# A change to a kernel

A Trainium2 kernel in raw Bass. Each change is traced through the code before it is run; then its result is given, and at the end why.

## The inputs

From the reference program:

~~~python
kernel_name = 'mk_decoder_postln_d1_seqx_r8_07e46f'
~~~

The reference program's inputs, by name, type and shape:

~~~text
x: float32 [4, 256, 256]
ctx_1024: float32 [4, 256, 128]
L0_attn_w_qkv: float32 [6144, 256]
L0_attn_w_o: float32 [256, 2048]
L0_xattn_Wq: float32 [128, 128]
L0_xattn_bq: float32 [128]
L0_xattn_Wk: float32 [128, 128]
L0_xattn_bk: float32 [128]
L0_ffn_weight: float32 [256, 256]
L0_ffn_gate_w: float32 [8, 256]
L0_ffn_A_w: float32 [8, 16, 256]
L0_ffn_B_w: float32 [8, 256, 16]
~~~

## The kernel

This version passes the check below. Parts that the changes do not touch are left out, as marked.

~~~python
from contextlib import ExitStack
import concourse.bass as bass
from concourse import mybir
F32 = mybir.dt.float32
F32R = mybir.dt.float32r
ALU = mybir.AluOpType
ACT = mybir.ActivationFunctionType
AX = mybir.AxisListType
P = 128
BATCH, SEQ, DM = 4, 256, 256
HEADS, HD, WINDOW = 16, 128, 64
CTX = 128
EXPERTS, RANK = 8, 16
LORA_ALPHA = 16.0
EPS = 1e-5
SCALE = float(HD) ** -0.5
TOK = BATCH * SEQ
KT = DM // P
TILES = TOK // P
GROUPS = HEADS // 2
SLOTS = 4
HALVES = BATCH // 2
PASS = GROUPS * 2 // SLOTS
UNITS = HALVES * PASS * SLOTS
LAST_IT = HALVES * PASS - 1
PAIR = 2 * SEQ
S0 = SEQ // 2
S1 = SEQ - WINDOW
SW = S0 + S1
FW = DM + EXPERTS + EXPERTS * RANK
PIECE = 512
QK_H0, QK_H1, WV, WO = range(4)
LOADED = 16
def build(nc, x_nat, x_T, ctx_T, w_qk, w_v, w_o, cross_wT, ffn_T, lora_bT,
          rope_cos, rope_sin, score_mask, identity, below, out):
    ctx = ExitStack()
    with ctx:
        def sb(name, shape, dt=F32):
            return ctx.enter_context(nc.sbuf_tensor(name, shape, dt))
        def bank(name):
            return ctx.enter_context(nc.psum_tensor(name, [P, 512], F32))
        def sem(name):
            return ctx.enter_context(nc.semaphore(name))
# ... lines 44 to 89 left out
        before = sb("before", [P, TILES, EXPERTS, 2, EXPERTS])
# ... lines 91 to 99 left out
        def x1_T(part):
            i, n = part
            return energy[:, i // 2 % 2, :, i % 2 * P:(i % 2 + n) * P]
        def x2_T(part):
            i, n = part
            return energy[:, 2 + i // 2 % 2, :, i % 2 * P:(i % 2 + n) * P]
        def ff(part):
            i, n = part
            return ff_sb[:, i // 2 % 2, i % 2:i % 2 + n, :]
        def lora_t(part):
            i, n = part
            return lora[:, 0, i // 2 % 2, i % 2 * P:(i % 2 + n) * P].rearrange("p (m n) -> p m n", n=P)
        def lora_tT(part):
            i, n = part
            return lora[:, 1, i // 2 % 2, i % 2 * P:(i % 2 + n) * P]
        def rows(part):
            i, n = part
            return acc[:, i:i + n, :]
        def residual_in_bank(part):
            return part[0] >= 4
        def end(part):
            return part[0] + part[1]
# ... lines 122 to 134 left out
        ctx_in = [sem(f"ctx_in{i}") for i in range(2)]
        xT_in, tab_in, ffn_in = (sem(n) for n in ("xT_in", "tab_in", "ffn_in"))
        piece_in = [sem(f"piece_in{i}") for i in range(4)]
        hi_done = [sem(f"hi_done{i}") for i in range(4)]
# ... lines 139 to 147 left out
        q_scaled, k_scaled, q_rotated, k_rotated = (
            sem(n) for n in ("q_scaled", "k_scaled", "q_rotated", "k_rotated"))
        scores_ready, masked_done, exp_done, rinv_done, probs_done = (
            sem(n) for n in ("scores_ready", "masked_done", "exp_done", "rinv_done", "probs_done"))
        t_ready, t_copied, o_ready = sem("t_ready"), sem("t_copied"), sem("o_ready")
        head_hi_done, head_done = sem("head_hi_done"), sem("head_done")
# ... lines 154 to 157 left out
        ln_rstd = [sem(f"ln_rstd{i}") for i in range(3)]
        x1_done, x1T_ready, x1T_copied = sem("x1_done"), sem("x1T_ready"), sem("x1T_copied")
        xm_ready, x2_summed, x2_done, x2T_ready, x2T_copied = (
            sem(n) for n in ("xm_ready", "x2_summed", "x2_done", "x2T_ready", "x2T_copied"))
        ff_ready, ff_copied, base_done, lmax_done, lexp_done, gate_step, lora_done = (
            sem(n) for n in ("ff_ready", "ff_copied", "base_done", "lmax_done", "lexp_done", "gate_step",
                             "lora_done"))
        lT_ready, lT_copied, f_ready, x3_summed, x3_done = (
            sem(n) for n in ("lT_ready", "lT_copied", "f_ready", "x3_summed", "x3_done"))
        out_done = sem("out_done")
        loop_half = [0]
        def back(it, slot, n):
            turns, slot = divmod(slot - n, SLOTS)
            return (it + turns if turns else it), slot
        def present(it, slot, n):
            return not isinstance(it, int) or 0 <= SLOTS * it + slot - n < UNITS
        def first(it):
            return isinstance(it, int) and it == 0
        def half_of(it):
            return it // PASS if isinstance(it, int) else loop_half[0]
        def group_of(it, slot):
            return it * 2 + (slot // 2 - GROUPS * half_of(it))
        def wait(eng, semaphore, it, slot, each, plus):
            value = it * (each * SLOTS) + (each * slot + plus)
            if not isinstance(value, int) or value > 0:
                eng.wait_ge(semaphore, value)
        def wait_piece(eng, semaphore, it, slot, each=1):
            eng.wait_ge(semaphore, it * (2 * each) + each * (slot // 2 + 1))
        def all_steps(eng, step):
            for slot in range(SLOTS):
                step(0, slot)
            loop_half[0] = 0
            with eng.Fori(1, PASS) as it:
                for slot in range(SLOTS):
                    step(it, slot)
            for slot in range(SLOTS):
                step(PASS, slot)
            loop_half[0] = 1
            with eng.Fori(PASS + 1, 2 * PASS - 1) as it:
                for slot in range(SLOTS):
                    step(it, slot)
            for slot in range(SLOTS):
                step(LAST_IT, slot)
        B0, B1 = (0, 2), (2, 2)
        T4, T5, T6, T7 = ((i, 1) for i in range(4, TILES))
        def first_of_second_half(it, slot):
            return isinstance(it, int) and it == PASS and slot == 0
        def last(it, slot, n):
            return isinstance(it, int) and it == LAST_IT and slot == n
        def staged(piece):
            if piece == WV:
                return stage[:, piece, :].rearrange("p (k n) -> p k n", k=KT)
            return stage[:, piece, :]
# ... lines 211 to 218 left out
        def _(sp):
# ... lines 220 to 228 left out
            load(QK_H0, 0, 0)
            sp.dma_start(cosT[:, :], rope_cos).then_inc(tab_in, 16)
            sp.dma_start(sinT[:, :], rope_sin).then_inc(tab_in, 16)
            load(QK_H1, 0, 0)
            load(WV, 0, 0)
            sp.dma_start(mask[:, :], score_mask).then_inc(tab_in, 16)
            sp.dma_start(ident[:, :], identity).then_inc(tab_in, 16)
            load(WO, 0, 0)
            sp.dma_start(acc[:, :, :], x_nat).then_inc(y_added, LOADED)
# ... lines 238 to 259 left out
            load(QK_H1, 2 * GROUPS - 1, GROUPS - 1)
            for part in (B0, B1, T4, T5, T6, T7):
                sp.wait_ge(x3_done, end(part))
                sp.dma_start(out[:, part[0]:end(part), :], rows(part)).then_inc(out_done, 16)
            sp.wait_ge(out_done, 16 * 6)
        @block.tensor
        def _(pe):
            def three_passes(dst, w, x, first, last):
                for n, (a, b) in enumerate(((0, 0), (0, 1), (1, 0))):
                    mm = pe.matmul(dst, w[a], x[b], start=first and n == 0, stop=last and n == 2)
                return mm
# ... lines 271 to 277 left out
            def q_project(it, slot):
                wait_piece(pe, lo_done[slot % 2], it, slot)
                wait(pe, q_scaled, it, slot, 1, 0)
                project(bank_q, 0, it, slot).then_inc(q_ready, 1)
            def k_project(it, slot):
                wait(pe, k_scaled, it, slot, 1, 0)
                project(bank_k, 1, it, slot).then_inc(k_ready, 1)
            def v_project(it, slot):
                if half_of(it) == 0:
                    wait_piece(pe, lo_done[WV], it, slot)
                if first(it):
                    wait(pe, v_copied, it, slot, 1, 0)
                else:
                    wait(pe, y_added, it, slot, 1, LOADED - 3)
                for m in range(2):
                    tok = half_of(it) * PAIR + (slot % 2) * SEQ + m * P
                    for k in range(KT):
                        rhs = [v[:, k, bass.ds(group_of(it, slot) * (2 * HD), 2 * HD)] for v in (v_hi, v_lo)]
                        mm = three_passes(bank_vy[:, m * 2 * HD:(m + 1) * 2 * HD],
                                          (x_hi[:, k, tok:tok + P], x_lo[:, k, tok:tok + P]),
                                          rhs, k == 0, k == KT - 1)
                mm.then_inc(v_ready, 1)
            def scores(it, slot):
                wait(pe, q_rotated, it, slot, 1, 1)
                wait(pe, k_rotated, it, slot, 1, 1)
                q, k = qr[:, slot % 2, :], kr[:, slot % 2, :]
                for b in range(2):
                    wait(pe, masked_done, it, slot, 2, b - 1)
                    o = b * SEQ
                    pe.matmul(bank_s[b][:, 0:S0], q[:, o:o + P], k[:, o:o + P], start=True, stop=True)
                    pe.matmul(bank_s[b][:, S0:SW], q[:, o + P:o + SEQ], k[:, o + WINDOW:o + SEQ],
                              start=True, stop=True).then_inc(scores_ready, 1)
            def transposes(it, slot):
                for b in range(2):
                    wait(pe, probs_done, it, slot, 2, b + 1)
                    wait(pe, t_copied, it, slot, 2, b - 1)
                    t, p = bank_t[b], probs[:, b, :]
                    pe.transpose(t[:, 0:P], p[:, 0:P], ident[:, :])
                    pe.transpose(t[:, P:P + WINDOW], p[0:WINDOW, P:2 * P], ident[0:WINDOW, 0:WINDOW])
                    pe.transpose(t[:, P + WINDOW:SW], p[:, 2 * P:3 * P], ident[:, :]).then_inc(t_ready, 1)
            def attend(it, slot):
                pair, j = divmod(slot, 2)
                wait(pe, head_done, it, slot, 1, 0)
                for b in range(2):
                    wait(pe, v_copied, it, 2 * pair, 1, b + 1)
                    wait(pe, t_copied, it, slot, 2, b + 1)
                    o = b * SEQ
                    v = vals[:, pair, b, :, j * HD:(j + 1) * HD]
                    pe.matmul(bank_o[:, o:o + P + WINDOW], v[:, 0, :], probs_T[:, b, 0:P + WINDOW],
                              start=True, stop=False, skip_group_check=True)
                    pe.matmul(bank_o[:, o + P:o + SEQ], v[:, 1, :], probs_T[:, b, P + WINDOW:SW],
                              start=False, stop=True, skip_group_check=True).then_inc(o_ready, 1)
            def add_residual(part, bank, stop):
                return pe.matmul(bank[:, 0:DM], ident[:, :], acc[:, part[0], :], start=False, stop=stop)
            def last_out_project(part):
                i = part[0]
                pe.wait_ge(head_done, UNITS)
                c = (i - 4) * P
                for j in range(2):
                    o = ((GROUPS - 1) * 2 + j) * DM
                    mm = three_passes(bank_y[i][:, 0:DM],
                                      (head_hi[:, 2 + j, c:c + P], head_lo[:, 2 + j, c:c + P]),
                                      [w[:, o:o + DM] for w in (o_hi, o_lo)], j == 0, False)
                pe.wait_ge(y_added, LOADED + UNITS - 5 + i // 2)
                add_residual(part, bank_y[i], True).then_inc(last_y_ready, 1)
            def out_project(it, slot):
                pair, b = divmod(slot, 2)
                if half_of(it) == 0:
                    wait_piece(pe, lo_done[WO], it, slot)
                wait(pe, head_done, it, 2 * pair, 1, 2)
                if present(it, slot, -3):
                    wait(pe, v_copied, *back(it, slot, -3), 1, 1)
                else:
                    wait(pe, y_added, it, slot, 1, LOADED)
                for m in range(2):
                    c = b * SEQ + m * P
                    for j in range(2):
                        rhs = [w[:, bass.ds(group_of(it, slot) * (2 * DM) + j * DM, DM)] for w in (o_hi, o_lo)]
                        mm = three_passes(bank_vy[:, m * DM:(m + 1) * DM],
                                          (head_hi[:, 2 * pair + j, c:c + P], head_lo[:, 2 * pair + j, c:c + P]),
                                          rhs, j == 0, j == 1)
                mm.then_inc(y_ready, 1)
            def step(it, slot):
                if last(it, slot, 2):
                    pe.wait_ge(x2_summed, end(B0))
                if first_of_second_half(it, slot):
                    pe.wait_ge(x_split, 2)
                q_project(it, slot)
                if last(it, slot, 2):
                    x2_transposes(B0)
                k_project(it, slot)
                if last(it, slot, 2):
                    pe.wait_ge(masked_done, 2 * (UNITS - 3))
                    feed_forward(B0)
                if first(it) and slot == 0:
                    cross_energy()
                if first(it) and slot == 1:
                    cross_transposes()
                if present(it, slot, 1):
                    v_project(*back(it, slot, 1))
                if last(it, slot, 1):
                    pe.wait_ge(x1T_copied, end(B0))
                if last(it, slot, 2):
                    pe.wait_ge(x2T_copied, end(B0))
                if last(it, slot, 3):
                    pe.wait_ge(x1T_copied, end(B1))
                    pe.wait_ge(lT_copied, end(B0))
                if present(it, slot, 2):
                    transposes(*back(it, slot, 2))
                if first(it) and slot == 1:
                    pe.wait_ge(mix_copied, BATCH)
                if last(it, slot, 2):
                    pe.wait_ge(ff_copied, end(B0))
                if present(it, slot, 1):
                    scores(*back(it, slot, 1))
                if last(it, slot, 1):
                    pe.wait_ge(q_scaled, UNITS - 2)
                    cross_mix(B0)
                if last(it, slot, 3):
                    pe.wait_ge(q_scaled, UNITS)
                    lora_add(B0)
                if present(it, slot, 2):
                    attend(*back(it, slot, 2))
                if present(it, slot, 4):
                    out_project(*back(it, slot, 4))
                if last(it, slot, 0):
                    x1_transposes(B0)
                if last(it, slot, 2):
                    x1_transposes(B1)
                    lora_transposes(B0)
            def cross_project():
                for n in range(4):
                    pe.wait_ge(ctx_in[n // 2], (32, 16)[n // 2])
                    w, o = (xq_w, xk_w)[n % 2], (n // 2) * PAIR
                    pe.matmul(proj_bank[n][:, :], w[:, :], ctx_sb[:, o:o + PAIR],
                              start=True, stop=True).then_inc(xproj_ready, 1)
            def cross_energy():
                pe.wait_ge(xproj_copied, 4)
                for b in range(BATCH):
                    for m in range(2):
                        o = b * SEQ
                        mm = pe.matmul(proj_bank[b][:, m * SEQ:(m + 1) * SEQ],
                                       xq_sb[:, o + m * P:o + (m + 1) * P], xk_sb[:, o:o + SEQ],
                                       start=True, stop=True)
                    mm.then_inc(energy_ready, 1)
            def cross_transposes():
                for b in range(BATCH):
                    pe.wait_ge(energy_done, b + 1)
                    for k in range(2):
                        for m in range(2):
                            c = k * SEQ + m * P
                            mm = pe.transpose(proj_bank[b][:, c:c + P], energy[:, b, m, k * P:(k + 1) * P],
                                              ident[:, :])
                    mm.then_inc(mix_ready, 1)
            def transpose_part(part, dst):
                i, n = part
                for k in range(KT):
                    for m in range(n):
                        c = (k * n + m) * P
                        mm = pe.transpose(dst[:, c:c + P], acc[:, i + m, k * P:(k + 1) * P], ident[:, :])
                return mm
            def x1_transposes(part):
                pe.wait_ge(x1_done, end(part))
                transpose_part(part, bank_x1T[part[0]]).then_inc(x1T_ready, part[1])
            def cross_mix(part):
                i, n = part
                pe.wait_ge(x1T_copied, end(part))
                for m in range(n):
                    for k in range(KT):
                        mm = pe.matmul(bank_xm[i][:, m * SEQ:(m + 1) * SEQ], x1_T(part)[:, k, m * P:(m + 1) * P],
                                       mix_T[:, i // 2, k, :], start=(k == 0),
                                       stop=(k == KT - 1 and not residual_in_bank(part)))
                if residual_in_bank(part):
                    mm = add_residual(part, bank_xm[i], True)
                mm.then_inc(xm_ready, n)
            def x2_transposes(part):
                pe.wait_ge(x2_done, end(part))
                transpose_part(part, bank_x2T[part[0]]).then_inc(x2T_ready, part[1])
            def feed_forward(part):
                i, n = part
                pe.wait_ge(x2T_copied, end(part))
                if part == B0:
                    pe.wait_ge(ffn_in, 48)
                for m in range(n):
                    for k in range(KT):
                        mm = pe.matmul(bank_ff[i][m][:, 0:FW], x2_T(part)[:, k, m * P:(m + 1) * P],
                                       ffn_w[:, k, :], start=(k == 0), stop=(k == KT - 1))
                    mm.then_inc(ff_ready, 1)
            def last_gates(part):
                pe.wait_ge(x2T_copied, end(part))
                for k in range(KT):
                    mm = pe.matmul(bank_x2T[part[0]][:, DM:FW], x2_T(part)[:, k, :], ffn_w[:, k, DM:FW],
                                   start=(k == 0), stop=(k == KT - 1))
                mm.then_inc(ff_ready, 1)
            def last_dense(part):
                for k in range(KT):
                    pe.matmul(bank_f[part[0]][:, 0:DM], x2_T(part)[:, k, :], ffn_w[:, k, 0:DM],
                              start=(k == 0), stop=False)
                add_residual(part, bank_f[part[0]], False)
            def lora_transposes(part):
                i, n = part
                pe.wait_ge(lora_done, end(part))
                for m in range(n):
                    mm = pe.transpose(bank_lT[i][:, m * P:(m + 1) * P], lora_t(part)[:, m, :], ident[:, :])
                mm.then_inc(lT_ready, n)
            def lora_add(part):
                i, n = part
                pe.wait_ge(lT_copied, end(part))
                for m in range(n):
                    mm = pe.matmul(bank_f[i][:, m * DM:(m + 1) * DM], lora_tT(part)[:, m * P:(m + 1) * P],
                                   lora_b[:, :], start=not residual_in_bank(part), stop=True)
                mm.then_inc(f_ready, n)
            cross_project()
            pe.wait_ge(x_split, 1)
            pe.wait_ge(tab_in, 64)
            all_steps(pe, step)
            scores(LAST_IT, 3)
            pe.wait_ge(x3_summed, end(B0))
            cross_mix(B1)
            transposes(LAST_IT, 2)
            v_project(LAST_IT, 3)
            attend(LAST_IT, 2)
            out_project(LAST_IT, 0)
            pe.wait_ge(k_scaled, UNITS)
            x2_transposes(B1)
            transposes(LAST_IT, 3)
            pe.wait_ge(masked_done, 2 * UNITS)
            feed_forward(B1)
            attend(LAST_IT, 3)
            out_project(LAST_IT, 1)
            last_out_project(T4)
            pe.wait_ge(ff_copied, end(B1))
            last_out_project(T5)
            lora_transposes(B1)
            last_out_project(T6)
            lora_add(B1)
            pe.wait_ge(y_added, LOADED + UNITS - 2)
            last_out_project(T7)
            x1_transposes(T4)
            x1_transposes(T5)
            cross_mix(T4)
            pe.wait_ge(x3_summed, end(B1))
            x1_transposes(T6)
            cross_mix(T5)
            x1_transposes(T7)
            cross_mix(T6)
            x2_transposes(T4)
            cross_mix(T7)
            last_gates(T4)
            last_dense(T4)
            x2_transposes(T5)
            last_gates(T5)
            last_dense(T5)
            x2_transposes(T6)
            last_gates(T6)
            lora_transposes(T4)
            lora_add(T4)
            last_dense(T6)
            x2_transposes(T7)
            last_gates(T7)
            lora_transposes(T5)
            lora_add(T5)
            last_dense(T7)
            for part in (T6, T7):
                lora_transposes(part)
                lora_add(part)
        @block.vector
        def _(dve):
            def q_scale(it, slot):
                rotate(it, slot, q_ready, q_rotated, bank_q, 0).then_inc(q_scaled, 1)
            def k_scale(it, slot):
                rotate(it, slot, k_ready, k_rotated, bank_k, 2).then_inc(k_scaled, 1)
            def rotate(it, slot, ready, rotated, src, n):
                wait(dve, ready, it, slot, 1, 1)
                wait(dve, rotated, it, slot, 1, 0)
                h = HD // 2
                dve.tensor_tensor(rope[:, n, :], src[:, :], cosT[:, :], ALU.mult)
                dve.tensor_tensor(rope[0:h, n + 1, :], src[h:HD, :], sinT[h:HD, :], ALU.mult)
                return dve.tensor_tensor(rope[h:HD, n + 1, :], src[0:h, :], sinT[0:h, :], ALU.mult)
            def mask_and_max(it, slot):
                for b in range(2):
                    wait(dve, scores_ready, it, slot, 2, b + 1)
                    wait(dve, exp_done, it, slot, 2, b - 1)
                    dve.memset(carrier[0:1, 2 * slot + b:2 * slot + b + 1], 0.0)
                    for t, (a, z) in enumerate(((0, S0), (S0, SW))):
                        last = dve.tensor_tensor_reduce(masked[:, b, a:z], bank_s[b][:, a:z], mask[:, a:z],
                                                        -SCALE, 3e38, ALU.add, ALU.min, nmin[:, b, t:t + 1])
                    last.then_inc(masked_done, 1)
            def normalise(it, slot):
                for b in range(2):
                    wait(dve, exp_done, it, slot, 2, b + 1)
                    dve.reciprocal(rinv[:, b, :], rsum[:, b, :]).then_inc(rinv_done, 1)
                    wait(dve, rinv_done, it, slot, 2, b + 1)
                    dve.tensor_scalar(probs[:, b, 0:S0], probs[:, b, 0:S0], rinv[:, b, 0:1], None, ALU.mult)
                    dve.tensor_scalar(probs[:, b, P + WINDOW:], probs[:, b, P + WINDOW:], rinv[:, b, 1:2],
                                      None, ALU.mult).then_inc(probs_done, 1)
            def head_low(it, slot):
                wait(dve, head_hi_done, it, slot, 1, 1)
                dve.tensor_tensor(head_lo[:, slot, :], bank_o[:, :], head_hi[:, slot, :].bitcast(F32),
                                  ALU.subtract).then_inc(head_done, 1)
            def add_output(it, slot):
                wait(dve, y_ready, it, slot, 1, 1)
                wait(dve, y_added, it, slot, 1, LOADED)
                sums = rows((4 * half_of(it) + 2 * (slot % 2), 2)).rearrange("p m n -> p (m n)")
                dve.tensor_tensor(sums, bank_vy[:, :], sums, ALU.add).then_inc(y_added, 1)
            def cross_max(b):
                dve.wait_ge(energy_ready, b + 1)
                dve.tensor_reduce(xmax[:, b, :], proj_bank[b][:, :].rearrange("p (m n) -> p m n", m=2),
                                  AX.X, ALU.max, negate=True).then_inc(xmax_done, 1)
            def cross_normalise(b):
                dve.wait_ge(xexp_done, b + 1)
                dve.reciprocal(xinv[:, b, :], xsum[:, b, :]).then_inc(xinv_done, 1)
                dve.wait_ge(xinv_done, b + 1)
                for m in range(2):
                    last = dve.tensor_scalar(energy[:, b, m, :], energy[:, b, m, :], xinv[:, b, m:m + 1],
                                             None, ALU.mult)
                last.then_inc(energy_done, 1)
            def split_x_first():
                dve.wait_ge(xT_in, 16)
                dve.tensor_copy(x_hi[:, :, 0:PAIR], x_first).then_inc(xhi_done, 1)
                dve.wait_ge(xhi_done, 1)
                dve.tensor_tensor(x_lo[:, :, 0:PAIR], x_first, x_hi[:, :, 0:PAIR].bitcast(F32),
                                  ALU.subtract).then_inc(x_split, 1)
            def step(it, slot):
                q_scale(it, slot)
                k_scale(it, slot)
                if last(it, slot, 0):
                    norm_sums(0, B0)
                if last(it, slot, 1):
                    norm_sums(0, B1)
                if first(it) and slot == 0:
                    for b in range(BATCH):
                        cross_max(b)
                    for b in range(BATCH):
                        cross_normalise(b)
                if last(it, slot, 2):
                    gating(B0)
                if present(it, slot, 1):
                    mask_and_max(*back(it, slot, 1))
                if last(it, slot, 0):
                    norm_apply(0, B0, x1_done)
                if present(it, slot, 1):
                    normalise(*back(it, slot, 1))
                if last(it, slot, 1):
                    ln2_sums(B0)
                if last(it, slot, 2):
                    norm_apply(0, B1, x1_done)
                if last(it, slot, 3):
                    ln3_sums(B0)
                if present(it, slot, 4):
                    add_output(*back(it, slot, 4))
                if last(it, slot, 1):
                    norm_apply(1, B0, x2_done)
                if present(it, slot, 2):
                    head_low(*back(it, slot, 2))
                if last(it, slot, 3):
                    norm_apply(2, B0, x3_done)
            counted = 0
            def summed(part, m):
                return bank_y[m][:, 0:DM] if residual_in_bank(part) else acc[:, m, :]
            def norm_sums(norm, part):
                nonlocal counted
                i, n = part
                for m in range(i, i + n):
                    dve.bn_stats(stats[:, m, :], summed(part, m)).then_inc(ln_stats, 1)
                counted += n
                dve.wait_ge(ln_stats, counted)
                for m in range(i, i + n):
                    last = dve.bn_aggr(moments[:, norm, m, :], stats[:, m, :])
                last.then_inc(ln_moments[norm], n)
            def norm_apply(norm, part, done):
                dve.wait_ge(ln_rstd[norm], end(part))
                for m in range(part[0], end(part)):
                    dve.tensor_scalar(acc[:, m, :], summed(part, m), moments[:, norm, m, 0:1],
                                      rstd[:, norm, m:m + 1], ALU.subtract, ALU.mult).then_inc(done, 1)
            def last_sums(norm, part, ready, value):
                dve.wait_ge(ready, value)
                norm_sums(norm, part)
            def ln2_sums(part):
                i, n = part
                dve.wait_ge(x1_done, end(part))
                dve.wait_ge(xm_ready, end(part))
                dve.tensor_tensor(rows(part), bank_xm[i][:, 0:n * DM].rearrange("p (m n) -> p m n", m=n),
                                  rows(part), ALU.add).then_inc(x2_summed, n)
                dve.wait_ge(x2_summed, end(part))
                norm_sums(1, part)
            gates = 0
            def counted_gate(instruction):
                nonlocal gates
                gates += 1
                instruction.then_inc(gate_step, 1)
                return gates
            def gating(part):
                (i, n), e8, z = part, EXPERTS, end(part)
                f = ff(part)
                logit = f[:, :, DM:DM + e8]
                dve.wait_ge(ff_copied, z)
                dve.tensor_reduce(nlmax[:, i:z], logit, AX.X, ALU.max, negate=True).then_inc(lmax_done, n)
                for t in range(i, z):
                    other = logit[:, t - i, :].unsqueeze(1).to_broadcast([P, e8, e8])
                    mine = logit[:, t - i, :].unsqueeze(2).to_broadcast([P, e8, e8])
                    larger, equal = before[:, t, :, 0, :], before[:, t, :, 1, :]
                    compared = counted_gate(dve.tensor_tensor(equal, other, mine, ALU.is_equal))
                    dve.tensor_tensor(larger, other, mine, ALU.is_gt)
                    dve.wait_ge(gate_step, compared)
                    made = counted_gate(dve.tensor_tensor(
                        equal, equal, tri[:, :].rearrange("p (e f) -> p e f", f=e8), ALU.mult))
                dve.wait_ge(gate_step, made)
                made = counted_gate(dve.tensor_reduce(
                    rank[:, i * e8:z * e8], before[:, i:z, :, :, :].rearrange("p m e t f -> p (m e) (t f)"),
                    AX.X, ALU.add))
                dve.wait_ge(lexp_done, z)
                dve.wait_ge(gate_step, made)
                for t in range(i, z):
                    made = counted_gate(dve.scalar_tensor_tensor(
                        chosen[:, t, :], rank[:, t * e8:(t + 1) * e8], 1.5, lexp[:, t, :], ALU.is_lt, ALU.mult,
                        accum_out=gsum[:, t:t + 1]))
                dve.wait_ge(gate_step, made)
                made = counted_gate(dve.reciprocal(ginv[:, i:z], gsum[:, i:z]))
                dve.wait_ge(gate_step, made)
                for t in range(i, z):
                    dve.scalar_tensor_tensor(lora_t(part)[:, t - i, :].rearrange("p (e r) -> p e r", e=e8),
                                             f[:, t - i, DM + e8:FW].rearrange("p (e r) -> p e r", e=e8),
                                             ginv[:, t:t + 1],
                                             chosen[:, t, :].unsqueeze(2).to_broadcast([P, e8, RANK]),
                                             ALU.mult, ALU.mult).then_inc(lora_done, 1)
            def ln3_sums(part):
                i, n = part
                dve.wait_ge(base_done, end(part))
                dve.wait_ge(f_ready, end(part))
                dve.tensor_tensor(rows(part), bank_f[i][:, 0:n * DM].rearrange("p (m n) -> p m n", m=n),
                                  rows(part), ALU.add).then_inc(x3_summed, n)
                dve.wait_ge(x3_summed, end(part))
                norm_sums(2, part)
            for b in range(2):
                dve.memset(probs[:, b, P:P + WINDOW], 0.0).then_inc(zeroed, 1)
            dve.memset(power[:, :], -0.5).then_inc(zeroed, 1)
            split_x_first()
            dve.wait_ge(x_split, 1)
            dve.wait_ge(tab_in, 64)
            all_steps(dve, step)
            mask_and_max(LAST_IT, 3)
            normalise(LAST_IT, 3)
            ln2_sums(B1)
            norm_apply(1, B1, x2_done)
            head_low(LAST_IT, 2)
            add_output(LAST_IT, 0)
            head_low(LAST_IT, 3)
            gating(B1)
            add_output(LAST_IT, 1)
            last_sums(0, T4, last_y_ready, 1)
            last_sums(0, T5, last_y_ready, 2)
            norm_apply(0, T4, x1_done)
            ln3_sums(B1)
            norm_apply(0, T5, x1_done)
            last_sums(0, T6, last_y_ready, 3)
            last_sums(0, T7, last_y_ready, 4)
            norm_apply(0, T6, x1_done)
            norm_apply(2, B1, x3_done)
            norm_apply(0, T7, x1_done)
            last_sums(1, T4, xm_ready, end(T4))
            last_sums(1, T5, xm_ready, end(T5))
            norm_apply(1, T4, x2_done)
            last_sums(1, T6, xm_ready, end(T6))
            norm_apply(1, T5, x2_done)
            last_sums(1, T7, xm_ready, end(T7))
            norm_apply(1, T6, x2_done)
            gating(T4)
            norm_apply(1, T7, x2_done)
            gating(T5)
            last_sums(2, T4, f_ready, end(T4))
            gating(T6)
            norm_apply(2, T4, x3_done)
            last_sums(2, T5, f_ready, end(T5))
            gating(T7)
            norm_apply(2, T5, x3_done)
            last_sums(2, T6, f_ready, end(T6))
            last_sums(2, T7, f_ready, end(T7))
            norm_apply(2, T6, x3_done)
            norm_apply(2, T7, x3_done)
        @block.scalar
        def _(act):
            def weight_high(piece, it, slot):
                wait_piece(act, piece_in[piece], it, slot, 16)
                if piece in (QK_H0, QK_H1):
                    wait(act, k_ready, it, slot, 1, -1)
                act.activation(weight_part(piece, it, slot, 0), staged(piece), ACT.Copy).then_inc(hi_done[piece], 1)
            def copy_probs(it, slot):
                for b in range(2):
                    wait(act, t_ready, it, slot, 2, b + 1)
                    wait(act, o_ready, it, slot, 2, b - 1)
                    act.activation(probs_T[:, b, :], bank_t[b][:, 0:SW], ACT.Copy).then_inc(t_copied, 1)
            def head_high(it, slot):
                wait(act, o_ready, it, slot, 2, 2)
                if not first(it):
                    wait(act, y_added, it, 2 * (slot // 2), 1, LOADED - 2)
                act.activation(head_hi[:, slot, :], bank_o[:, :], ACT.Copy).then_inc(head_hi_done, 1)
            def exps(it, slot):
                for b in range(2):
                    wait(act, masked_done, it, slot, 2, b + 1)
                    wait(act, t_ready, it, slot, 2, b - 1)
                    act.activation(probs[:, b, 0:S0], masked[:, b, 0:S0], ACT.Exp, bias=nmin[:, b, 0:1],
                                   scale=-1.0, accum_out=rsum[:, b, 0:1])
                    act.activation(probs[:, b, P + WINDOW:], masked[:, b, S0:SW], ACT.Exp, bias=nmin[:, b, 1:2],
                                   scale=-1.0, accum_out=rsum[:, b, 1:2]).then_inc(exp_done, 1)
            def copy_values(it, slot):
                pair, b = divmod(slot, 2)
                wait(act, v_ready, it, slot, 1, 1)
                wait(act, o_ready, it, 2 * pair, 2, -4)
                act.activation(vals[:, pair, b, :, :].rearrange("p m n -> p (m n)"), bank_vy[:, :],
                               ACT.Copy).then_inc(v_copied, 1)
            def step(it, slot):
                if present(it, slot, -1):
                    ahead = back(it, slot, -1)
                    weight_high(ahead[1] % 2, *ahead)
                if half_of(it) == 0:
                    weight_high((WV, WO)[slot % 2], it, slot)
                if last(it, slot, 2):
                    copy_x2T(B0)
                if first(it) and slot == 2:
                    act.wait_ge(xT2_in, 16)
                    act.activation(x_hi[:, :, PAIR:2 * PAIR], x_second, ACT.Copy).then_inc(xhi_done, 1)
                if first(it) and slot == 0:
                    cross_exps()
                if first(it) and slot == 1:
                    copy_mix()
                if last(it, slot, 2):
                    copy_ff(B0)
                if present(it, slot, 1):
                    copy_values(*back(it, slot, 1))
                if present(it, slot, 2):
                    copy_probs(*back(it, slot, 2))
                if last(it, slot, 2):
                    gate_exps(B0)
                if present(it, slot, 1):
                    exps(*back(it, slot, 1))
                if present(it, slot, 2):
                    head_high(*back(it, slot, 2))
                if last(it, slot, 0):
                    copy_x1T(B0)
                if last(it, slot, 2):
                    copy_x1T(B1)
                    copy_loraT(B0)
            def cross_exps():
                for b in range(BATCH):
                    act.wait_ge(xmax_done, b + 1)
                    for m in range(2):
                        last = act.activation(energy[:, b, m, :], proj_bank[b][:, m * SEQ:(m + 1) * SEQ], ACT.Exp,
                                              bias=xmax[:, b, m:m + 1], accum_out=xsum[:, b, m:m + 1])
                    last.then_inc(xexp_done, 1)
            def copy_mix():
                for b in range(BATCH):
                    act.wait_ge(mix_ready, b + 1)
                    act.activation(mix_T[:, b, :, :].rearrange("p k n -> p (k n)"), proj_bank[b][:, :],
                                   ACT.Copy).then_inc(mix_copied, 1)
            def add_bias(n):
                act.wait_ge(xproj_ready, n + 1)
                act.wait_ge(ctx_in[0], 32)
                dst, o = (xq_sb, xk_sb)[n % 2], (n // 2) * PAIR
                act.activation(dst[:, o:o + PAIR], proj_bank[n][:, :], ACT.Identity,
                               bias=xbias[:, n % 2:n % 2 + 1]).then_inc(xproj_copied, 1)
            def copy_T(src, dst, part, copied):
                n = part[1] * P
                act.activation(dst, src[:, 0:KT * n].rearrange("p (k n) -> p k n", k=KT),
                               ACT.Copy).then_inc(copied, part[1])
            def copy_x1T(part):
                act.wait_ge(x1T_ready, end(part))
                copy_T(bank_x1T[part[0]], x1_T(part), part, x1T_copied)
            def copy_x2T(part):
                act.wait_ge(x2T_ready, end(part))
                copy_T(bank_x2T[part[0]], x2_T(part), part, x2T_copied)
            def copy_ff(part):
                o = DM if residual_in_bank(part) else 0
                for m in range(part[1]):
                    act.wait_ge(ff_ready, part[0] + m + 1)
                    act.activation(ff(part)[:, m, o:FW], bank_ff[part[0]][m][:, o:FW],
                                   ACT.Copy).then_inc(ff_copied, 1)
            def gate_exps(part):
                act.wait_ge(lmax_done, end(part))
                for m in range(part[1]):
                    i = part[0] + m
                    act.activation(lexp[:, i, :], ff(part)[:, m, DM:DM + EXPERTS], ACT.Exp,
                                   bias=nlmax[:, i:i + 1]).then_inc(lexp_done, 1)
            def copy_loraT(part):
                act.wait_ge(lT_ready, end(part))
                act.activation(lora_tT(part), bank_lT[part[0]][:, 0:part[1] * P],
                               ACT.Copy, scale=LORA_ALPHA).then_inc(lT_copied, part[1])
            add_bias(0)
            weight_high(QK_H0, 0, 0)
            for n in (1, 2, 3):
                add_bias(n)
            act.wait_ge(zeroed, 3)
            all_steps(act, step)
            exps(LAST_IT, 3)
            copy_probs(LAST_IT, 2)
            copy_values(LAST_IT, 3)
            head_high(LAST_IT, 2)
            copy_x2T(B1)
            copy_probs(LAST_IT, 3)
            copy_ff(B1)
            head_high(LAST_IT, 3)
            gate_exps(B1)
            copy_loraT(B1)
            for part in (T4, T5, T6, T7):
                copy_x1T(part)
            copy_x2T(T4)
            copy_ff(T4)
            copy_x2T(T5)
            copy_ff(T5)
            gate_exps(T4)
            copy_x2T(T6)
            copy_ff(T6)
            copy_loraT(T4)
            gate_exps(T5)
            copy_x2T(T7)
            copy_ff(T7)
            copy_loraT(T5)
            gate_exps(T6)
            copy_loraT(T6)
            gate_exps(T7)
            copy_loraT(T7)
        @block.gpsimd
        def _(pool):
# ... lines 901 to 904 left out
                                   ALU.subtract).then_inc(lo_done[piece], 1)
            def rotate(it, slot, scaled, n, dst, rotated):
                wait(pool, scaled, it, slot, 1, 1)
                wait(pool, scores_ready, it, slot, 2, -2)
                pool.tensor_tensor(dst[:, slot % 2, :], rope[:, n, :], rope[:, n + 1, :],
                                   ALU.add).then_inc(rotated, 1)
            def step(it, slot):
                if present(it, slot, -1):
                    ahead = back(it, slot, -1)
                    weight_low(ahead[1] % 2, *ahead)
                if half_of(it) == 0:
                    weight_low((WV, WO)[slot % 2], it, slot)
                rotate(it, slot, q_scaled, 0, qr, q_rotated)
                rotate(it, slot, k_scaled, 2, kr, k_rotated)
                if first(it) and slot == 2:
                    pool.wait_ge(xhi_done, 2)
                    pool.tensor_tensor(x_lo[:, :, PAIR:2 * PAIR], x_second,
                                       x_hi[:, :, PAIR:2 * PAIR].bitcast(F32), ALU.subtract).then_inc(x_split, 1)
                if last(it, slot, 0):
                    inverse_std(0, B0)
                if last(it, slot, 1):
                    inverse_std(0, B1)
                if last(it, slot, 1):
                    inverse_std(1, B0)
                if last(it, slot, 2):
                    add_dense(B0)
                if last(it, slot, 3):
                    inverse_std(2, B0)
            count = 0
            def inverse_std(norm, part):
                nonlocal count
                i, z = part[0], end(part)
                pool.wait_ge(ln_moments[norm], z)
                pool.tensor_scalar(veps[:, norm, i:z], moments[:, norm, i:z, 1], EPS, None,
                                   ALU.add).then_inc(ln_veps, 1)
                count += 1
                pool.wait_ge(ln_veps, count)
                pool.tensor_tensor(rstd[:, norm, i:z], veps[:, norm, i:z], power[:, 0:z - i],
                                   ALU.pow).then_inc(ln_rstd[norm], z - i)
            def add_dense(part):
                pool.wait_ge(ff_copied, end(part))
                pool.tensor_tensor(rows(part), rows(part), ff(part)[:, :, 0:DM],
                                   ALU.add).then_inc(base_done, part[1])
            pool.wait_ge(zeroed, 3)
            weight_low(QK_H0, 0, 0)
            all_steps(pool, step)
            inverse_std(1, B1)
            add_dense(B1)
            inverse_std(0, T4)
            inverse_std(0, T5)
            inverse_std(2, B1)
            inverse_std(0, T6)
            inverse_std(0, T7)
            for part in (T4, T5, T6, T7):
                inverse_std(1, part)
            for part in (T4, T5, T6, T7):
                inverse_std(2, part)
def kernel(**inputs):
# ... lines 963 to 995 left out
    lay |= {
        "rope_cos": np.tile(np.concatenate([cos, cos]), (1, 2)),
        "rope_sin": np.tile(np.concatenate([sin, -sin]), (1, 2)),
        "score_mask": np.where(seen, f32(0), f32(-1e30)),
        "identity": np.eye(P, dtype=f32),
        "below": np.tile((expert[None, :] < expert[:, None]).astype(f32).reshape(1, -1), (P, 1)),
# ... lines 1002 to 1004 left out
    for name, value in lay.items():
        arrays[name + "_dram"] = np.ascontiguousarray(value)
        args.append(nc.dram_tensor(name + "_dram", value.shape, F32, kind="ExternalInput").ap())
    args.append(nc.dram_tensor("out_dram", (P, TILES, DM), F32, kind="ExternalOutput").ap())
# ... lines 1009 to 1013 left out
~~~

## The check

Each version is built for the chip and then run in the instruction-level simulator with its race detector on. The run must end, and the outputs must be finite and agree with the reference within bounds. A version can fail by a data race, a semaphore race, a deadlock, NaN or inf, wrong values, a read of memory that it has not written, or a refusal by the build. The simulator fills memory that was never written with NaN and refuses most reads of bytes that still belong to an earlier tile. The race detector takes semaphore waits and drains, with what follows from them, as order. Queue order serves between TensorE's matmuls and transposes, except in the row-tile case below; on another engine it does not order a compute instruction's write after an earlier compute instruction's read, whatever the distance. It also counts as data races, when nothing orders them, two engines on one PSUM bank and 32-partition quadrant, reads included; two matmuls from different row tiles of one tiling mode into one bank and quadrant; and two Pool instructions in which different Q7 cores both read or both write the same 16 partitions, the cores being counted from each operand's start partition. A wait on an engine's compute instruction covers its earlier compute instructions. Most reads of SBUF or PSUM bytes last written under another tensor's name are refused, padding included.

## Change 1, to the kernel above

~~~diff
--- before.py
+++ after.py
@@ -363,22 +363,25 @@
                 if first_of_second_half(it, slot):
                     pe.wait_ge(x_split, 2)
                 q_project(it, slot)
+                if last(it, slot, 1):
+                    x1_transposes(B0)
+                if last(it, slot, 3):
+                    x1_transposes(B1)
+                    lora_transposes(B0)
+                k_project(it, slot)
                 if last(it, slot, 2):
                     x2_transposes(B0)
-                k_project(it, slot)
-                if last(it, slot, 2):
-                    pe.wait_ge(masked_done, 2 * (UNITS - 3))
-                    feed_forward(B0)
                 if first(it) and slot == 0:
                     cross_energy()
                 if first(it) and slot == 1:
                     cross_transposes()
                 if present(it, slot, 1):
                     v_project(*back(it, slot, 1))
+                if last(it, slot, 2):
+                    pe.wait_ge(masked_done, 2 * (UNITS - 3))
+                    feed_forward(B0)
                 if last(it, slot, 1):
                     pe.wait_ge(x1T_copied, end(B0))
-                if last(it, slot, 2):
-                    pe.wait_ge(x2T_copied, end(B0))
                 if last(it, slot, 3):
                     pe.wait_ge(x1T_copied, end(B1))
                     pe.wait_ge(lT_copied, end(B0))
@@ -386,25 +389,20 @@
                     transposes(*back(it, slot, 2))
                 if first(it) and slot == 1:
                     pe.wait_ge(mix_copied, BATCH)
-                if last(it, slot, 2):
-                    pe.wait_ge(ff_copied, end(B0))
-                if present(it, slot, 1):
-                    scores(*back(it, slot, 1))
                 if last(it, slot, 1):
                     pe.wait_ge(q_scaled, UNITS - 2)
                     cross_mix(B0)
+                if last(it, slot, 2):
+                    pe.wait_ge(ff_copied, end(B0))
                 if last(it, slot, 3):
                     pe.wait_ge(q_scaled, UNITS)
                     lora_add(B0)
+                if present(it, slot, 1):
+                    scores(*back(it, slot, 1))
                 if present(it, slot, 2):
                     attend(*back(it, slot, 2))
                 if present(it, slot, 4):
                     out_project(*back(it, slot, 4))
-                if last(it, slot, 0):
-                    x1_transposes(B0)
-                if last(it, slot, 2):
-                    x1_transposes(B1)
-                    lora_transposes(B0)
             def cross_project():
                 for n in range(4):
                     pe.wait_ge(ctx_in[n // 2], (32, 16)[n // 2])
@@ -421,6 +419,7 @@
                                        start=True, stop=True)
                     mm.then_inc(energy_ready, 1)
             def cross_transposes():
+                pe.wait_ge(tab_in, 64)
                 for b in range(BATCH):
                     pe.wait_ge(energy_done, b + 1)
                     for k in range(2):
@@ -489,21 +488,20 @@
                 mm.then_inc(f_ready, n)
             cross_project()
             pe.wait_ge(x_split, 1)
-            pe.wait_ge(tab_in, 64)
             all_steps(pe, step)
+            transposes(LAST_IT, 2)
             scores(LAST_IT, 3)
             pe.wait_ge(x3_summed, end(B0))
             cross_mix(B1)
-            transposes(LAST_IT, 2)
+            attend(LAST_IT, 2)
             v_project(LAST_IT, 3)
-            attend(LAST_IT, 2)
+            transposes(LAST_IT, 3)
             out_project(LAST_IT, 0)
             pe.wait_ge(k_scaled, UNITS)
             x2_transposes(B1)
-            transposes(LAST_IT, 3)
+            attend(LAST_IT, 3)
             pe.wait_ge(masked_done, 2 * UNITS)
             feed_forward(B1)
-            attend(LAST_IT, 3)
             out_project(LAST_IT, 1)
             last_out_project(T4)
             pe.wait_ge(ff_copied, end(B1))
@@ -524,20 +522,20 @@
             x2_transposes(T4)
             cross_mix(T7)
             last_gates(T4)
+            x2_transposes(T5)
             last_dense(T4)
-            x2_transposes(T5)
             last_gates(T5)
+            x2_transposes(T6)
             last_dense(T5)
-            x2_transposes(T6)
             last_gates(T6)
+            x2_transposes(T7)
             lora_transposes(T4)
+            last_dense(T6)
             lora_add(T4)
-            last_dense(T6)
-            x2_transposes(T7)
             last_gates(T7)
             lora_transposes(T5)
+            last_dense(T7)
             lora_add(T5)
-            last_dense(T7)
             for part in (T6, T7):
                 lora_transposes(part)
                 lora_add(part)
@@ -601,35 +599,34 @@
             def step(it, slot):
                 q_scale(it, slot)
                 k_scale(it, slot)
-                if last(it, slot, 0):
-                    norm_sums(0, B0)
-                if last(it, slot, 1):
-                    norm_sums(0, B1)
                 if first(it) and slot == 0:
                     for b in range(BATCH):
                         cross_max(b)
                     for b in range(BATCH):
                         cross_normalise(b)
-                if last(it, slot, 2):
-                    gating(B0)
                 if present(it, slot, 1):
                     mask_and_max(*back(it, slot, 1))
                 if last(it, slot, 0):
-                    norm_apply(0, B0, x1_done)
-                if present(it, slot, 1):
-                    normalise(*back(it, slot, 1))
+                    norm_sums(0, B0)
+                    norm_sums(0, B1)
                 if last(it, slot, 1):
                     ln2_sums(B0)
                 if last(it, slot, 2):
-                    norm_apply(0, B1, x1_done)
+                    gating(B0)
                 if last(it, slot, 3):
                     ln3_sums(B0)
+                if present(it, slot, 1):
+                    normalise(*back(it, slot, 1))
                 if present(it, slot, 4):
                     add_output(*back(it, slot, 4))
+                if present(it, slot, 2):
+                    head_low(*back(it, slot, 2))
+                if last(it, slot, 0):
+                    norm_apply(0, B0, x1_done)
                 if last(it, slot, 1):
                     norm_apply(1, B0, x2_done)
-                if present(it, slot, 2):
-                    head_low(*back(it, slot, 2))
+                if last(it, slot, 2):
+                    norm_apply(0, B1, x1_done)
                 if last(it, slot, 3):
                     norm_apply(2, B0, x3_done)
             counted = 0
@@ -719,8 +716,8 @@
             mask_and_max(LAST_IT, 3)
             normalise(LAST_IT, 3)
             ln2_sums(B1)
+            head_low(LAST_IT, 2)
             norm_apply(1, B1, x2_done)
-            head_low(LAST_IT, 2)
             add_output(LAST_IT, 0)
             head_low(LAST_IT, 3)
             gating(B1)
@@ -792,6 +789,11 @@
                     weight_high(ahead[1] % 2, *ahead)
                 if half_of(it) == 0:
                     weight_high((WV, WO)[slot % 2], it, slot)
+                if last(it, slot, 1):
+                    copy_x1T(B0)
+                if last(it, slot, 3):
+                    copy_x1T(B1)
+                    copy_loraT(B0)
                 if last(it, slot, 2):
                     copy_x2T(B0)
                 if first(it) and slot == 2:
@@ -801,23 +803,18 @@
                     cross_exps()
                 if first(it) and slot == 1:
                     copy_mix()
+                if present(it, slot, 1):
+                    copy_values(*back(it, slot, 1))
                 if last(it, slot, 2):
                     copy_ff(B0)
-                if present(it, slot, 1):
-                    copy_values(*back(it, slot, 1))
                 if present(it, slot, 2):
                     copy_probs(*back(it, slot, 2))
+                if present(it, slot, 1):
+                    exps(*back(it, slot, 1))
                 if last(it, slot, 2):
                     gate_exps(B0)
-                if present(it, slot, 1):
-                    exps(*back(it, slot, 1))
                 if present(it, slot, 2):
                     head_high(*back(it, slot, 2))
-                if last(it, slot, 0):
-                    copy_x1T(B0)
-                if last(it, slot, 2):
-                    copy_x1T(B1)
-                    copy_loraT(B0)
             def cross_exps():
                 for b in range(BATCH):
                     act.wait_ge(xmax_done, b + 1)
@@ -868,14 +865,14 @@
                 add_bias(n)
             act.wait_ge(zeroed, 3)
             all_steps(act, step)
+            copy_probs(LAST_IT, 2)
             exps(LAST_IT, 3)
-            copy_probs(LAST_IT, 2)
+            head_high(LAST_IT, 2)
             copy_values(LAST_IT, 3)
-            head_high(LAST_IT, 2)
+            copy_probs(LAST_IT, 3)
             copy_x2T(B1)
-            copy_probs(LAST_IT, 3)
+            head_high(LAST_IT, 3)
             copy_ff(B1)
-            head_high(LAST_IT, 3)
             gate_exps(B1)
             copy_loraT(B1)
             for part in (T4, T5, T6, T7):
@@ -922,7 +919,6 @@
                                        x_hi[:, :, PAIR:2 * PAIR].bitcast(F32), ALU.subtract).then_inc(x_split, 1)
                 if last(it, slot, 0):
                     inverse_std(0, B0)
-                if last(it, slot, 1):
                     inverse_std(0, B1)
                 if last(it, slot, 1):
                     inverse_std(1, B0)
~~~

### Trace

1. The hunks in order.
   - PE `step`: `x1_transposes(B0)` moves from the end of slot 0 to slot 1. `x1_transposes(B1)` and `lora_transposes(B0)` move from the end of slot 2 to slot 3. `x2_transposes(B0)` goes behind `k_project`, `feed_forward(B0)` behind `v_project`, and the separate `x2T_copied` wait goes. `cross_mix(B0)` and `lora_add(B0)` go ahead of `scores`.
   - PE start: the `tab_in` wait moves into `cross_transposes`.
   - PE tail: transposes, attend, `v_project` and scores are reordered. Last parts: x2 transposes, `last_dense` and `lora_add` swap.
   - DVE `step`: norm, gating and ln work is placed differently around `mask_and_max`, `normalise` and `head_low`. DVE tail: `head_low(LAST_IT, 2)` moves ahead of `norm_apply(1, B1, ...)`.
   - ACT `step` and tail: copies are reordered.
   - Pool: `inverse_std(0, B1)` moves to slot 0.

2. Constants: PASS = 4, LAST_IT = 7, UNITS = 32. The last iteration holds units 28 to 31.

3. Does the moved `tab_in` wait leave `ident` unloaded at a use? The first PE use is `cross_transposes` at slot 1, which now waits for 64. The first `transposes` comes at slot 2. The mask is a DVE operand, and DVE keeps its own `dve.wait_ge(tab_in, 64)`. Closed.

4. Slot 1 of iteration 7 on PE: q(29), `x1_transposes(B0)`, k(29), v(28), `x1T_copied` ≥ 2, transposes(27), `q_scaled` ≥ 30, `cross_mix(B0)`, scores(28). `x1_done` = 2 comes from DVE at the end of slot 0, after Pool's `inverse_std(0, B0)`. ACT runs `copy_x1T(B0)` before `copy_values(28)`, with nothing in front that needs v(28). The bank map is left out. The kept `x1T_copied` wait still stands between the transposes into `bank_x1T` and the next `transposes`, and attend(26) had already waited for `t_copied`. No cycle here.

5. Does the removed `x2T_copied` wait expose a bank at slot 2? `feed_forward` begins with `pe.wait_ge(x2T_copied, end(part))` and now precedes transposes(28), so the order is kept. Its `masked_done` ≥ 58 is met by mask(28) in DVE slot 1, and `ff_copied` ≥ 2 still precedes scores(29).

6. Slot 2 on DVE: mask(29), then `gating(B0)`, which waits for `lexp_done`. ACT reaches `gate_exps(B0)` after exps(29). That needs `masked_done` for 29, already given, and `t_ready` up to 58 from transposes(28). No cycle.

7. Slot 3: `lora_transposes(B0)` needs `lora_done` ≥ 2 from slot 2. `lora_add(B0)` needs `q_scaled` ≥ 32, given by q_scale(31) at the start of the DVE step. `ln3_sums(B0)` follows mask(30), whose scores PE issues after `lora_add` without needing `ln3_sums`. Closed.

8. Pool slot 0: both `inverse_std` calls need `ln_moments[0]` up to 4, and DVE now sums both parts in slot 0. Agreed.

9. PE tail: transposes(30), scores(31), the `x3_summed` wait, `cross_mix(B1)`, attend(30), then v_project(31). Does attend(30) need anything from v_project(31)? In `attend`, `wait(pe, v_copied, it, 2 * pair, 1, b + 1)` with it = 7, slot = 2, pair = 1 gives 28 + 2 + b + 1, so 31 for b = 0 and 32 for b = 1. The need is real: `vals[:, pair, b, ...]` for b = 1 is written by `copy_values` of slot 3.

10. Who raises `v_copied` to 32? Only `copy_values` increments it, once per unit. `step` ran it for units 0 to 30, giving 31. The 32nd is `copy_values(LAST_IT, 3)`, which waits for `v_ready` ≥ 32. `v_ready` is incremented only by `v_project`. Units 0 to 30 give 31, and the 32nd is `v_project(LAST_IT, 3)`, placed after `attend(LAST_IT, 2)` on the same PE stream. PE waits at 32 before it can issue the project that leads to 32.

11. Does a regular step share this? Step slot 3 issues v(30) and attend(29), and attend(29) needs `v_copied` 29 and 30, already given. For attend(26) in step slot 0 of iteration 7, the value is 28, and v(27) precedes attend in that step. So only the tail breaks.

12. ACT tail: copy_probs(30), exps(31), then head_high(30), which needs `o_ready` 62. That also hangs on attend(30) b = 1, ahead of `copy_values(31)`. It is a second link in the same knot.

13. The swaps among the last parts keep each `last_dense` before its `lora_add`: T4, T5, T6 and T7 each have dense first, then `start=False`. Nothing earlier in this walk fails.

14. Forecast: every schedule reaches PE's wait for `v_copied` ≥ 32 with the value at 31, and its only supplier lies behind that wait. The run stops there, a certain deadlock ahead of any possible race in the tail.

Verdict before the run: it deadlocks (chance of passing: 2 in 100).

### Result

The version deadlocked.

~~~text
DeadlockException: Deadlock detected!
simulate(): machine quiescent with 8 timeline(s) still parked — deadlock:
  Core 0: ACT waits for PE, PE waits for ACT.
  The program has branches, so an instruction said to be still to come may never run.
  Core 0: ACT is stuck at I-3823 (EventSemaphore, just before kernel.py:771): o_ready (Sem145) is 61 and must be >= 62. PE I-1855 (Matmult, kernel.py:328) would add 1, but comes 2 instructions after I-1853, where PE is stuck; 2 more instructions would add to it.
  Core 0: PE is stuck at I-1853 (EventSemaphore, just before kernel.py:326): v_copied (Sem133) is 31 and must be >= 32. ACT I-3827 (Activation, kernel.py:784) would add 1, but comes 3 instructions after I-3823, where ACT is stuck.
  Core 0: PL is stuck at I-4193 (EventSemaphore, just before kernel.py:942): ff_copied (Sem168) is 2 and must be >= 4. ACT I-3840 (Activation, kernel.py:850) would add 1, but comes 12 instructions after I-3823, where ACT is stuck; 5 more instructions would add to it.
  Core 0: SP is stuck at I-151 (DMACopy, kernel.py:263): x3_done (Sem178) is 2 and must be >= 4. DVE I-3034 (TensorScalarPtr, kernel.py:648) would add 1, but comes 40 instructions after I-2969, where DVE is stuck; 5 more instructions would add to it.
  Core 0: DVE is stuck at I-2969 (TensorTensor, kernel.py:574): head_hi_done (Sem146) is 30 and must be >= 31. ACT I-3824 (Activation, kernel.py:771) would add 1, but comes 1 instruction after I-3823, where ACT is stuck; 1 more instruction would add to it.
~~~

## Trying a fix

Steps 9, 10 and 12 found it: PE I-1853 needs v_copied 32 and has 31, while ACT I-3823 needs o_ready 62 and has 61. The repair must move both v_project(LAST_IT, 3) ahead of attend(LAST_IT, 2) and copy_values(LAST_IT, 3) ahead of head_high(LAST_IT, 2).

~~~diff
--- before.py
+++ after.py
@@ -494,6 +494,6 @@
             pe.wait_ge(x3_summed, end(B0))
             cross_mix(B1)
+            v_project(LAST_IT, 3)
             attend(LAST_IT, 2)
-            v_project(LAST_IT, 3)
             transposes(LAST_IT, 3)
             out_project(LAST_IT, 0)
@@ -868,6 +868,6 @@
             copy_probs(LAST_IT, 2)
             exps(LAST_IT, 3)
+            copy_values(LAST_IT, 3)
             head_high(LAST_IT, 2)
-            copy_values(LAST_IT, 3)
             copy_probs(LAST_IT, 3)
             copy_x2T(B1)
~~~

v_project(31) needs only y_added 44, supplied by add_output(27), and copy_values(31) needs v_ready 32 and o_ready 56. Both precede attend(30), so v_copied reaches 32, and head_high(30) follows. The later waits in the tail recount without a cycle. The remaining risk is the reordered last parts, such as last_dense(T6) before lora_add(T4), because the bank map is left out and the deadlock hid that stretch. Chance of passing: 77 in 100.

The patched version passed the check.

The pass confirms that the two swaps together clear the deadlock and that the last-part order the forecast worried about holds in the simulator; the patched version was not run on a chip. The patch cures the fault and adds no wait. It gives up two of the change's tail moves: `attend(LAST_IT, 2)` ahead of the last project, and `head_high(LAST_IT, 2)` ahead of the last value copy. No run tested either swap alone.

## Why change 1 failed

An in-order engine cannot pass its own wait to reach the instruction that feeds it, directly or through another engine. Each inversion alone closes a cycle by the code. Before the change, both `v_project(LAST_IT, 3)` and `copy_values(LAST_IT, 3)` stood ahead of the waits that depend on them. A chip would hang too (not run), since the Trainium skill's page on debugging hangs names unsatisfiable semaphore waits as a cause.

The trace in hindsight. The forecast was right. Steps 9 and 10 decided it, and step 12 found the second link. PE reached the tail, so the in-loop moves of steps 4 to 8 get past PE's waits. Step 4 left the bank map open because its lines are left out; the patched version keeps those moves and passed the check. The same pass covers the swaps of step 13 in the simulator.

To carry over. When the tail of a software pipeline is reordered by hand, evaluate each wait's value for the last units and confirm that its supplier does not stand behind that wait, on any engine in the chain. Here `attend` for the first slot of a pair needs the values of both slots, so one unit's attend depends on the next unit's project and copy.
